# A change to a kernel

A Trainium2 kernel in raw Bass. Each change is traced through the code before it is run; then its result is given, and at the end why.

## The inputs

From the reference program:

~~~python
kernel_name = 'mk_gnn_preln_d1_gnn_r8_5a7bb6'
~~~

The reference program's inputs, by name, type and shape:

~~~text
x: float32 [12500, 16]
src: int32 [400000]
dst: int32 [400000]
edge_attr_8: float32 [400000, 8]
L0_gnn_edge_w: float32 [3, 8, 256]
L0_gnn_edge_b: float32 [3, 256]
L0_gnn_root_w: float32 [3, 16, 16]
L0_gnn_root_b: float32 [3, 16]
L0_gnn_bn_gamma: float32 [2, 16]
L0_gnn_bn_beta: float32 [2, 16]
L0_gnn_pred_w: float32 [16, 16]
L0_gnn_pred_b: float32 [16]
~~~

## The kernel

This version passes the check below. Parts that the changes do not touch are left out, as marked.

~~~python
from contextlib import ExitStack
import concourse.bass as bass
from concourse import mybir
P = 128
ALU = mybir.AluOpType
ACT = mybir.ActivationFunctionType
AX_X = mybir.AxisListType.X
F32 = mybir.dt.float32
F32R = mybir.dt.float32r
I16 = mybir.dt.int16
I32 = mybir.dt.int32
TILES = 25
PICKED = 8
FETCHED = TILES - PICKED
FOLD = 4
FOLD_BITS = 2
BANKS = 4
SLOTS = 5
PAIR = 2
CUT = 7
HALF = PICKED // 2
KEYS = 3
TURNS = 3
WIN = 112
NODE_P = 125
ROOM = 3
SUB = 4
EPS = 1e-5
CREDIT = SLOTS
def gnn_kernel(nc, x, src, dst, edge_attr, edge_w, edge_b, root_w, root_b, gamma, beta, pred_w, pred_b, out):
    N, D = x.shape
    E, F = edge_attr.shape
    L = edge_w.shape[0]
    FD = F * D
    GE = P * TILES
    G = E // GE
    BODIES = G // SLOTS
    PER = N // NODE_P
    CHUNKS = PER // SUB
    CN = NODE_P * SUB
    WINDOWS = -(-N // WIN)
    assert E == G * GE and G == BODIES * SLOTS and FD == P and D * (F + 1) <= 512
    assert N == NODE_P * PER and PER == CHUNKS * SUB and CHUNKS % SLOTS == 0 and CN <= 512
    FINE = -(-N // (P * FOLD))
    SELW = FINE * D
    assert SELW <= 512
    table = nc.dram_tensor("node_table", [N, D], F32, kind="Internal").ap()
    keys = nc.dram_tensor("edge_keys", [G * PICKED, P], I16, kind="Internal").ap()
    def parts(a, tail=""):
        v = a.rearrange(f"(g e) {tail} -> g e {tail}", g=G)
        return [w.rearrange(f"g (p j) {tail} -> g p j {tail}", p=P)
                for w in (v[:, 0:P * FETCHED], v[:, P * FETCHED:GE])]
# ... lines 53 to 56 left out
    with ExitStack() as ctx:
        def sb(name, shape, dt=F32):
            return ctx.enter_context(nc.sbuf_tensor(name, shape, dt))
        def ps(name, shape):
            return ctx.enter_context(nc.psum_tensor(name, shape, F32))
        def sem(name):
            return ctx.enter_context(nc.semaphore(name))
        idx = [sb(f"idx{u}", [P, FETCHED], I32) for u in range(SLOTS)]
        ea = [sb(f"ea{u}", [P, TILES, F]) for u in range(SLOTS)]
        xp = [sb(f"xp{i}", [P, TILES, D + FD]) for i in range(PAIR)]
# ... lines 67 to 70 left out
        xg = [sb(f"xg{u}", [P, TILES, D]) for u in range(SLOTS)]
# ... lines 72 to 79 left out
        nodes_raw, nodes_cut = (t[:].rearrange("p a b -> p (a b)")[:, 0:FOLD * SELW]
                                .rearrange("p (k f d) -> p k f d", k=FOLD, d=D) for t in xp)
        dst_rel = sb("dst_rel", [P, G, TILES])
        base_i = sb("base_i", [P, G], I32)
        far_i = sb("far_i", [P, 1], I32)
        scratch = xp[1][:].rearrange("p a b -> p (a b)")
        GP = G * PICKED
        assert PICKED == 2 * HALF and FOLD == 1 << FOLD_BITS and 3 * GP + PICKED * P // 2 <= TILES * (D + FD) and G <= P
        src_pick = scratch[:, 0:GP].bitcast(I32).rearrange("p (g j) -> p g j", g=G)
        src_int = scratch[:, GP:2 * GP].bitcast(I32).rearrange("p (g j) -> p g j", g=G)
        key_f = scratch[:, 2 * GP:3 * GP].rearrange("p (g j) -> p g j", g=G)
        key16 = scratch[0:G, 3 * GP:3 * GP + PICKED * P // 2].bitcast(I16).rearrange("q (c p) -> q c p", p=P)
        agg = sb("agg", [D, N + WIN])
        rows = sb("rows", [NODE_P, PER, D])
        x_nm = xp[0][0:NODE_P, :, :].rearrange("p a b -> p (a b)")[:, 0:PER * D].rearrange("p (m d) -> p m d", d=D)
        stage = [cut_room[0:NODE_P, 0, u * SUB * D:(u + 1) * SUB * D].rearrange("p (a b) -> p a b", b=D)
                 for u in range(SLOTS)]
# ... lines 97 to 111 left out
        low_id_i = sb("low_id_i", [P, FOLD], I32)
        col = sb("col", [P, P])
        row = sb("row", [P, 1])
        ident = sb("ident", [P, P])
        eps = sb("eps", [P, 1])
        z = sb("z", [WIN, D + FD])
        z_lower = sb("z_lower", [WIN, D + FD])
        zT = sb("zT", [P, WIN])
        zxT = sb("zxT", [D, WIN])
        low_p = col_i[:, 0:G].bitcast(F32)
        low_a = sb("low_a", [P, G])
# ... lines 123 to 131 left out
        bn_m = sb("bn_m", [D, 2])
        bn_d = sb("bn_d", [D, 1])
        bn_r = sb("bn_r", [D, 1])
        bn_a = sb("bn_a", [D, 1])
        bn_t = sb("bn_t", [D, 1])
        bn_b = sb("bn_b", [D, 1])
        bn_diag = sb("bn_diag", [D, 2 * D])
        far_idx = sb("far_idx", [P, TILES], I32)
        far_ea = sb("far_ea", [P, TILES, F])
        far_rel = sb("far_rel", [P, TILES])
        far_col = sb("far_col", [P, 1])
        far_col_i = sb("far_col_i", [P, 1], I32)
        bank = [ps(f"bank{i}", [P, 512]) for i in range(8)]
        p_z, p_agg = bank[0][0:WIN, 0:D + FD], bank[2][0:D, 0:WIN]
        p_parts = bank[0][0:WIN, 0:2 * (D + FD)]
        p_zT, p_zxT = bank[1][:, 0:WIN], bank[1][0:D, WIN:2 * WIN]
        p_sel = [bank[3 + i][:, 0:SELW] for i in range(BANKS)]
        p_t = [bank[i][0:NODE_P, 0:SUB * D].rearrange("p (m d) -> p m d", d=D) for i in range(TURNS)]
        p_norm = bank[6][0:NODE_P, 0:2 * D]
        p_r = [bank[i][0:D, 0:CN].rearrange("d (m p) -> d m p", m=SUB) for i in range(TURNS, 2 * TURNS)]
        s_const = sem("const_loaded")
        s_dst = sem("dst_loaded")
        s_iota = sem("iota_done")
        s_v = sem("vector_step")
        s_base = sem("base_step")
        s_baseT = sem("base_step_of_tensor")
        s_flag = sem("flag_ready")
        s_ident = sem("ident_ready")
        s_var = sem("variance_ready")
        s_std = sem("std_ready")
        s_rows = sem("rows_ready")
        s_table = sem("table_written")
        s_w = sem("weights_set")
        s_stats = sem("chunk_stats")
        s_bn = sem("norm_ready")
        s_first = sem("chunk_in_agg")
        s_stage = sem("chunk_staged")
# ... lines 169 to 174 left out
        s_node = sem("chunk_done")
        s_idx = [sem(f"edges_loaded{u}") for u in range(SLOTS)]
        s_gath = [sem(f"gathered{u}") for u in range(SLOTS)]
        s_src = sem("picked_sources_loaded")
        s_keyf = sem("keys_in_float")
        s_keyT = sem("keys_transposed")
        s_key16 = sem("keys_in_int16")
        s_keyd = sem("keys_written")
        s_key = [sem(f"keys_loaded{u}") for u in range(SLOTS)]
        s_nload = sem("nodes_loaded")
        s_tail = sem("tail_cleared")
        s_split = sem("upper_parts_ready")
        s_nodes = sem("nodes_split")
        s_dist = sem("distances_ready")
        s_low = sem("low_onehot_ready")
        s_pick = sem("tile_picked")
        s_taken = sem("pick_taken")
        s_xg = sem("picks_summed")
        s_xc = sem("rows_copied")
        s_hot = sem("onehot_ready")
        s_prod = sem("products_ready")
        s_seg = sem("segments_summed")
        s_cut = sem("products_cut")
        s_upper = sem("upper_parts_set")
        s_lower = sem("lower_parts_set")
        s_zl = sem("lower_sums_copied")
        s_z = sem("sums_joined")
        s_T = sem("sums_transposed")
        s_zT = sem("transposed_copied")
        s_mm = sem("messages_ready")
        s_add = sem("messages_added")
        s_x = sem("x_loaded")
        s_out = sem("output_written")
        s_mark = sem("wait_passed")
        s_fgo = sem("far_group_begun")
        s_fload = sem("far_edges_loaded")
        s_fgath = sem("far_gathered")
        s_fprod = sem("far_products_ready")
        s_fv = sem("far_vector_step")
        s_fhot = sem("far_onehot_ready")
# ... lines 215 to 221 left out
        def chunk_of(c):
            return agg[:, 0:N].rearrange("d (p m) -> d m p", m=PER)[:, bass.ds(c * SUB, SUB), :]
        def bodies(eng):
            yield 0, True, False
            with eng.Fori(1, BODIES - 1) as b:
                yield b, False, False
            yield BODIES - 1, False, True
        def node_chunks(eng, n0):
            with eng.Fori(0, CHUNKS // SLOTS) as cb:
                for u in range(SLOTS):
                    yield cb * SLOTS + u, u, n0 + cb * SLOTS + u
        def apart(eng):
            eng.sem_inc(s_mark, 1)
        FAR = WINDOWS - 1
        def farthest(eng):
            eng.wait_ge(s_flag, 1)
            return eng.value_load(far_i[0:1, 0:1], min_val=0, max_val=N)
        @block.sync
        def _(sp):
# ... lines 241 to 247 left out
            sp.dma_start(pw[:], pred_w).then_inc(s_const, 16)
            sp.dma_start(pb[:], pred_b[None, :].to_broadcast([NODE_P, D])).then_inc(s_const, 16)
            def write_table(layer):
                sp.wait_ge(s_rows, layer + 1)
                sp.dma_start(table.rearrange("(p m) d -> p m d", m=PER), rows[:]).then_inc(s_table, 16)
                sp.wait_ge(s_table, layer * 16 + 16)
                sp.wait_ge(s_tail, layer + 1)
                whole = N // P
                by_block = table[0:whole * P, :].rearrange("(m p) d -> p m d", p=P)
                for k in range(FOLD):
                    count = len(range(k, whole, FOLD))
                    sp.dma_start(nodes_raw[:, k, 0:count, :], by_block[:, k::FOLD, :]).then_inc(s_nload, 16)
                sp.dma_start(nodes_raw[0:N - whole * P, whole % FOLD, whole // FOLD, :],
                             table[whole * P:N, :]).then_inc(s_nload, 16)
            def load_far(layer):
                with sp.Fori(0, G) as g:
                    n = layer * G + g
                    sp.wait_ge(s_fgo, n + 1)
                    for cols, of_src, of_ea in ((cols_f, src_f, ea_f), (cols_p, src_p, ea_p)):
                        sp.dma_start(far_idx[:, cols], of_src[bass.ds(g, 1), :, :]
                                     .rearrange("g p j -> (g p) j")).then_inc(s_fload, 16)
                        sp.dma_start(far_ea[:, cols, :], of_ea[bass.ds(g, 1), :, :, :]
                                     .rearrange("g p j f -> (g p) j f")).then_inc(s_fload, 16)
            def load_edges(layer, b, u):
                sp.wait_ge(s_prod, layer * G + b * SLOTS + (u + 1))
                g = bass.ds(b * SLOTS + u, 1)
                sp.dma_start(idx[u][:], src_f[g, :, :].rearrange("g p j -> (g p) j")).then_inc(s_idx[u], 16)
                sp.dma_start(ea[u][:, cols_f, :], ea_f[g, :, :, :]
                             .rearrange("g p j f -> (g p) j f")).then_inc(s_idx[u], 16)
                sp.dma_start(ea[u][:, cols_p, :], ea_p[g, :, :, :]
                             .rearrange("g p j f -> (g p) j f")).then_inc(s_idx[u], 16)
            def load_keys(layer, b, u):
                sp.wait_ge(s_keyd, 16)
                sp.wait_ge(s_low, (layer * G + b * SLOTS) * 2 + (2 * u + 2 * CREDIT - 2))
                sp.dma_start(
                    key[u % KEYS][:].rearrange("p t e -> p (t e)"),
                    keys[bass.ds((b * SLOTS + u) * PICKED, PICKED), :].rearrange("(a t) e -> a (t e)", a=1)
                    .to_broadcast([P, PICKED * P])).then_inc(s_key[u], 16)
            AHEAD = 2
            def load_others(layer):
                for u in range(AHEAD, SLOTS):
                    load_keys(layer, 0, u)
                with sp.Fori(1, BODIES) as b:
                    for u in range(SLOTS):
                        load_edges(layer, b, u)
                        load_keys(layer, b, u)
                far = farthest(sp)
                with sp.If(far > WIN - 1):
                    load_far(layer)
                sp.sem_inc(s_mark, 1)
# ... lines 298 to 316 left out
        def _(pool):
# ... lines 318 to 321 left out
            def gather_far(layer):
                with pool.Fori(0, G) as g:
                    pool.wait_ge(s_fload, (layer * G + g) * 64 + 64)
                    apart(pool)
                    for j in range(TILES):
                        pool.indirect_dma_start(
                            out=xp[0][:, j, 0:D], out_offset=None, in_=table[:, :],
                            in_offset=bass.IndirectOffsetOnAxis(ap=far_idx[:, j:j + 1], axis=0),
                        ).then_inc(s_fgath, 16)
            def gather(layer):
                pool.wait_ge(s_table, layer * 16 + 16)
                apart(pool)
                with pool.Fori(0, BODIES) as b:
                    for u in range(SLOTS):
                        pool.wait_ge(s_idx[u], (layer * BODIES + b) * 48 + 48)
                        pool.wait_ge(s_seg, layer * G + b * SLOTS + (u + 1))
                        apart(pool)
                        for j in range(FETCHED):
                            pool.indirect_dma_start(
                                out=xg[u][:, j, :], out_offset=None, in_=table[:, :],
                                in_offset=bass.IndirectOffsetOnAxis(ap=idx[u][:, j:j + 1], axis=0),
                            ).then_inc(s_gath[u], 16)
                far = farthest(pool)
                with pool.If(far > WIN - 1):
                    gather_far(layer)
                pool.sem_inc(s_mark, 1)
# ... lines 348 to 351 left out
        def _(dve):
            steps = [0]
            def step(ins):
                steps[0] += 1
                ins.then_inc(s_v, 1)
                dve.wait_ge(s_v, steps[0])
            dve.sem_inc(s_xg, 1)
            dve.sem_inc(s_dist, 1)
            for _ in range(2 * CREDIT):
                dve.sem_inc(s_low, 1)
            for _ in range(PICKED):
                dve.sem_inc(s_taken, 1)
            def clear_tail():
                nc.vector.memset(nodes_raw[:, :, N // (P * FOLD):FINE, :], 0.0).then_inc(s_tail, 1)
            for _ in range(CREDIT):
                dve.sem_inc(s_prod, 1)
                dve.sem_inc(s_add, 1)
                dve.sem_inc(s_node, 1)
            dve.wait_ge(s_iota, 2 + FOLD)
            nc.vector.tensor_scalar(low_id[:], low_id_i[:], -1.0, None, ALU.mult)
            nc.vector.memset(one[:], 1.0)
            nc.vector.tensor_copy(col[:], col_i[:])
            nc.vector.memset(eps[:], EPS)
            nc.vector.memset(agg[:, N:N + WIN], 0.0)
            step(nc.vector.tensor_copy(row[:], row_i[:]))
            nc.vector.tensor_scalar(ident[:], col[:], row[:, 0:1], None, ALU.is_equal).then_inc(s_ident, 1)
            dve.wait_ge(s_x, 16)
            step(nc.vector.tensor_reduce(ln_m[:], x_nm, AX_X, ALU.add))
            step(nc.vector.tensor_scalar(ln_m[:], ln_m[:], 1.0 / D, None, ALU.mult))
            ln_mb = ln_m[:].unsqueeze(2).to_broadcast([NODE_P, PER, D])
            step(nc.vector.tensor_tensor(rows[:], x_nm, ln_mb, ALU.subtract))
            squares = (spread[0:NODE_P, :, :, :].rearrange("p a b c -> p (a b c)")[:, 0:PER * D]
                       .rearrange("p (m d) -> p m d", d=D))
            step(nc.vector.tensor_tensor(squares, rows[:], rows[:], ALU.mult))
            nc.vector.tensor_reduce(ln_v[:], squares, AX_X, ALU.add).then_inc(s_var, 1)
            dve.wait_ge(s_std, 1)
            step(nc.vector.reciprocal(ln_r[:], ln_v[:]))
            ln_rb = ln_r[:].unsqueeze(2).to_broadcast([NODE_P, PER, D])
            step(nc.vector.tensor_tensor(rows[:], rows[:], ln_rb, ALU.mult))
            clear_tail()
            nc.vector.tensor_scalar(rows[:], rows[:], 0.0, None, ALU.max).then_inc(s_rows, 1)
            dve.wait_ge(s_src, 16)
            step(nc.vector.tensor_scalar(src_int, src_pick, 7 + FOLD_BITS, None, ALU.logical_shift_right))
            step(nc.vector.tensor_copy(fine[:].rearrange("p (g j) -> p g j", g=G), src_int))
            step(nc.vector.tensor_scalar(src_int, src_pick, P * FOLD - 1, None, ALU.bitwise_and))
            nc.vector.tensor_copy(key_f, src_int).then_inc(s_keyf, 1)
            for c in range(PICKED):
                dve.wait_ge(s_keyT, c + 1)
                nc.vector.tensor_copy(key16[:, c, :], bank[c % 2][0:G, 0:P]).then_inc(s_key16, 1)
            dve.wait_ge(s_dst, 32)
            step(nc.vector.tensor_copy(dst_rel[:], dst_rel[:].bitcast(I32)))
# ... lines 403 to 405 left out
            dve.wait_ge(s_baseT, 1)
            step(nc.vector.tensor_reduce(low_c[:], bank[0][0:G, 0:P], AX_X, ALU.min))
            nc.vector.tensor_scalar(low_d[:], ident[0:G, 0:G], low_c[:], None, ALU.mult).then_inc(s_base, 1)
            dve.wait_ge(s_baseT, 2)
            nc.vector.tensor_copy(base_i[:], bank[1][:, 0:G])
            step(nc.vector.tensor_copy(low_a[:], bank[1][:, 0:G]))
            low_b = low_a[:].unsqueeze(2).to_broadcast([P, G, TILES])
            step(nc.vector.tensor_tensor(dst_rel[:], dst_rel[:], low_b, ALU.subtract))
            nc.vector.tensor_reduce(far_p[:], dst_rel[:].rearrange("p g j -> p (g j)"), AX_X,
                                    ALU.max).then_inc(s_base, 1)
            dve.wait_ge(s_baseT, 3)
            step(nc.vector.tensor_reduce(far_a[0:1, :], bank[0][0:1, 0:P], AX_X, ALU.max))
            nc.vector.tensor_copy(far_i[0:1, :], far_a[0:1, :]).then_inc(s_flag, 1)
            def set_weights(layer):
                nc.vector.tensor_copy(w_now[:], w_all[:, bass.ds(layer, 1), :].rearrange("p l o -> p (l o)"))
                nc.vector.tensor_copy(eb_now[:], eb_all[:, bass.ds(layer, 1), :].rearrange("p l o -> p (l o)"))
                nc.vector.tensor_copy(rw_now[:], rw_all[:, bass.ds(layer, 1), :].rearrange("p l o -> p (l o)")
                                      ).then_inc(s_w, 1)
            def root_sums(layer):
                for c, u, n in node_chunks(dve, layer * 2 * CHUNKS):
                    dve.wait_ge(s_root, n + (1 + CREDIT))
                    nc.vector.tensor_scalar(chunk_of(c), p_r[u % TURNS], rb_all[:, bass.ds(layer, 1)], None,
                                            ALU.add).then_inc(s_node, 1)
                dve.wait_ge(s_node, (layer * 2 + 1) * CHUNKS + CREDIT)
                apart(dve)
            def segments_far(layer):
                with dve.Fori(0, G) as g:
                    n = layer * G + g
                    done = n * (1 + 3 * FAR)
                    dve.sem_inc(s_fgo, 1)
                    nc.vector.tensor_copy(far_rel[:], dst_rel[:, bass.ds(g, 1), :].rearrange("p g j -> p (g j)"))
                    nc.vector.tensor_copy(far_col[:], low_a[:, bass.ds(g, 1)]).then_inc(s_fv, 1)
                    dve.wait_ge(s_fload, n * 64 + 64)
                    dve.wait_ge(s_fgath, n * (16 * TILES) + 16 * TILES)
                    products(xp[0], xp[0][:, :, 0:D], far_ea).then_inc(s_fprod, 1)
                    with dve.Fori(0, FAR) as w:
                        m = n * FAR + w
                        dve.wait_ge(s_fv, done + w * 3 + 1)
                        nc.vector.tensor_scalar(far_rel[:], far_rel[:], -float(WIN), None, ALU.add).then_inc(s_fv, 1)
                        nc.vector.tensor_scalar(far_col[:], far_col[:], float(WIN), float(N), ALU.add,
                                                ALU.min).then_inc(s_fv, 1)
                        dve.wait_ge(s_fv, done + w * 3 + 3)
                        onehots(hot[0], far_rel[:]).then_inc(s_fhot, 1)
                        nc.vector.tensor_copy(far_col_i[:], far_col[:]).then_inc(s_fv, 1)
                        dve.wait_ge(s_fv, done + w * 3 + 4)
                        apart(dve)
                        base = dve.value_load(far_col_i[0:1, 0:1], min_val=0, max_val=N)
                        here = agg[:, bass.ds(base, WIN)]
                        dve.wait_ge(s_fmm, m + 1)
                        nc.vector.tensor_tensor(here, here, p_agg, ALU.add).then_inc(s_fadd, 1)
                        dve.wait_ge(s_fadd, m + 1)
                        apart(dve)
            def onehots(buf, rel):
                return nc.vector.tensor_tensor(
                    buf[:], col[:, 0:WIN].unsqueeze(1).to_broadcast([P, TILES, WIN]),
                    rel.unsqueeze(2).to_broadcast([P, TILES, WIN]), ALU.is_equal)
            def products(buf, rows_of, features):
                xj = rows_of.unsqueeze(2).to_broadcast([P, TILES, F, D])
                ef = features[:].unsqueeze(3).to_broadcast([P, TILES, F, D])
                return nc.vector.tensor_tensor(
                    buf[:, :, D:D + FD].rearrange("p j (f d) -> p j f d", d=D), xj, ef, ALU.mult)
            def split_nodes(layer):
                dve.wait_ge(s_keyd, 16)
                dve.wait_ge(s_nload, (layer + 1) * (16 * (FOLD + 1)))
                nc.vector.tensor_scalar(nodes_cut.bitcast(I32), nodes_raw.bitcast(I32), -(1 << 12), None,
                                        ALU.bitwise_and).then_inc(s_split, 1)
                dve.wait_ge(s_split, layer + 1)
                nc.vector.tensor_copy(nodes[1][:], nodes_cut)
                nc.vector.tensor_tensor(nodes[0][:], nodes_raw, nodes_cut, ALU.subtract).then_inc(s_nodes, 1)
                dve.wait_ge(s_nodes, layer + 1)
            def compare_targets(layer, b, u):
                k = layer * G + b * SLOTS + u
                dve.wait_ge(s_seg, k + (CREDIT if u % SLOTS == 0 else CREDIT - 1))
                rel = dst_rel[:, bass.ds(b * SLOTS + u, 1), :].rearrange("p g j -> p (g j)")
                onehots(hot[u % SLOTS % PAIR], rel).then_inc(s_hot, 1)
            def take_picks(layer, b, u, half):
                k = layer * G + b * SLOTS + u
                t0, t1 = half * HALF, (half + 1) * HALF
                for t in range(t0, t1):
                    n = k * PICKED + t
                    dve.wait_ge(s_pick, n + (1 + PICKED))
                    if t == t0:
                        dve.wait_ge(s_xg, k * 2 + (half + 1))
                    nc.vector.scalar_tensor_tensor(
                        spread[:, t - t0, :, :].rearrange("p d f -> p f d"),
                        col[:, 0:FINE].unsqueeze(2).to_broadcast([P, FINE, D]),
                        fine[:, bass.ds((b * SLOTS + u) * PICKED + t, 1)],
                        p_sel[t % BANKS].rearrange("p (f d) -> p f d", d=D),
                        ALU.is_equal, ALU.mult).then_inc(s_taken, 1)
                dve.wait_ge(s_taken, k * PICKED + (t1 + PICKED))
                nc.vector.tensor_reduce(xg[u % SLOTS][:, FETCHED + t0:FETCHED + t1, :], spread[:, 0:t1 - t0, :, :],
                                        AX_X, ALU.add).then_inc(s_xg, 1)
            def multiply(layer, b, u):
                k = layer * G + b * SLOTS + u
                body = layer * BODIES + b
                dve.wait_ge(s_idx[u], body * 48 + 48)
                dve.wait_ge(s_gath[u], body * (16 * FETCHED) + 16 * FETCHED)
                dve.wait_ge(s_xg, k * 2 + 3)
                dve.wait_ge(s_seg, k + (CREDIT if u == 0 else CREDIT - 1))
                products(xp[u % PAIR], xg[u][:], ea[u]).then_inc(s_prod, 1)
            def cut_upper(layer, b, u):
                k = layer * G + b * SLOTS + u
                dve.wait_ge(s_xc, k + 1)
                dve.wait_ge(s_prod, k + (1 + CREDIT))
                nc.vector.tensor_scalar(xcut.bitcast(I32), xp[u % PAIR][:, 0:CUT, :].bitcast(I32), -(1 << 12), None,
                                        ALU.bitwise_and).then_inc(s_cut, 1)
            def take_lower(layer, b, u):
                k = layer * G + b * SLOTS + u
                dve.wait_ge(s_cut, k + 1)
                dve.wait_ge(s_seg, k + CREDIT)
                nc.vector.tensor_tensor(xparts[:, :, 1, :], xp[u % PAIR][:, 0:CUT, :], xcut,
                                        ALU.subtract).then_inc(s_lower, 1)
            def join(k):
                dve.wait_ge(s_zl, k + 1)
                nc.vector.tensor_tensor(z[:], z_lower[:], p_z, ALU.add).then_inc(s_z, 1)
            def add(layer, b, u):
                k = layer * G + b * SLOTS + u
                base = dve.value_load(base_i[0:1, bass.ds(b * SLOTS + u, 1)], min_val=0, max_val=N - 1)
                here = agg[:, bass.ds(base, WIN)]
                dve.wait_ge(s_mm, k + 1)
                dve.wait_ge(s_add, k + CREDIT)
                nc.vector.tensor_tensor(here, here, p_agg, ALU.add).then_inc(s_add, 1)
            def segments(layer):
                take_picks(layer, 0, 0, 0)
                take_picks(layer, 0, 0, 1)
                for b, first, last in bodies(dve):
                    for u in range(SLOTS):
                        another = not (last and u == SLOTS - 1)
                        early = (u + 1) % SLOTS != 0
                        multiply(layer, b, u)
                        if not (first and u == 0):
                            join(layer * G + b * SLOTS + u - 1)
                        if another:
                            take_picks(layer, b, u + 1, 0)
                        cut_upper(layer, b, u)
                        take_lower(layer, b, u)
                        if another:
                            if early:
                                compare_targets(layer, b, u + 1)
                            take_picks(layer, b, u + 1, 1)
                        if not (first and u == 0):
                            add(layer, b, u - 1)
                        if another and not early:
                            compare_targets(layer, b, u + 1)
                join(layer * G + (G - 1))
                add(layer, BODIES - 1, SLOTS - 1)
                dve.wait_ge(s_add, layer * G + (G + CREDIT))
                apart(dve)
                far = farthest(dve)
                with dve.If(far > WIN - 1):
                    segments_far(layer)
                dve.sem_inc(s_mark, 1)
            dve.wait_ge(s_const, 8 * 16)
            set_weights(0)
            compare_targets(0, 0, 0)
            split_nodes(0)
            root_sums(0)
            BN_STEPS = 6
            with dve.Fori(0, L - 1) as layer:
                segments(layer)
                taken = [0]
                def link(ins):
                    taken[0] += 1
                    ins.then_inc(s_v, 1)
                    dve.wait_ge(s_v, layer * BN_STEPS + (steps[0] + taken[0]))
                dve.sem_inc(s_sum, 1)
                clear_tail()
                for c, u, n in node_chunks(dve, (layer * 2 + 1) * CHUNKS):
                    nc.vector.bn_stats(bn_s[:, bass.ds(c, 1), :].rearrange("d c s -> d (c s)"),
                                       agg[:, bass.ds(c * CN, CN)]).then_inc(s_stats, 1)
                    dve.wait_ge(s_root, n + (1 + CREDIT))
                    nc.vector.tensor_copy(rows[:, bass.ds(c * SUB, SUB), :], p_t[u % TURNS]).then_inc(s_node, 1)
                dve.wait_ge(s_stats, layer * CHUNKS + CHUNKS)
# ... lines 579 to 590 left out
                dve.wait_ge(s_norm, layer + 1)
                dve.wait_ge(s_node, (layer * 2 + 2) * CHUNKS + CREDIT)
                apart(dve)
                scale, shift = (p_norm[:, i * D:(i + 1) * D].unsqueeze(1).to_broadcast([NODE_P, PER, D])
                                for i in range(2))
                link(nc.vector.tensor_tensor(rows[:], rows[:], scale, ALU.mult))
                link(nc.vector.tensor_tensor(rows[:], rows[:], shift, ALU.add))
                assert taken[0] == BN_STEPS
                nc.vector.tensor_scalar(rows[:], rows[:], 0.0, None, ALU.max).then_inc(s_rows, 1)
                compare_targets(layer + 1, 0, 0)
# ... lines 601 to 605 left out
            for c, u, n in node_chunks(dve, (2 * L - 1) * CHUNKS):
                dve.wait_ge(s_root, n + (1 + CREDIT))
                nc.vector.tensor_tensor(rows[:, bass.ds(c * SUB, SUB), :], p_t[u % TURNS],
                                        x_nm[:, bass.ds(c * SUB, SUB), :], ALU.add).then_inc(s_node, 1)
            dve.wait_ge(s_node, 2 * L * CHUNKS + CREDIT)
            nc.vector.tensor_tensor(rows[:], rows[:], pb[:].unsqueeze(1).to_broadcast([NODE_P, PER, D]),
                                    ALU.add).then_inc(s_rows, 1)
        @block.scalar
        def _(act):
# ... lines 615 to 621 left out
            with act.Fori(0, CHUNKS // SLOTS) as cb:
                for u in range(SLOTS):
                    c = cb * SLOTS + u
                    nc.scalar.activation(stage[u], rows[:, bass.ds(c * SUB, SUB), :], ACT.Copy).then_inc(s_stage, 1)
                for u in range(SLOTS):
                    c = cb * SLOTS + u
                    act.wait_ge(s_chT, cb * SLOTS + (u + 1))
                    nc.scalar.activation(chunk_of(c), p_r[u % TURNS], ACT.Copy).then_inc(s_first, 1)
            act.wait_ge(s_key16, PICKED)
            act.dma_start(keys.rearrange("(c q) p -> q c p", q=G), key16).then_inc(s_keyd, 16)
            act.wait_ge(s_first, CHUNKS)
            def normed(number, function=ACT.Relu, **norm):
                for c, u, n in node_chunks(act, number * CHUNKS):
                    act.wait_ge(s_root, n + 1)
                    nc.scalar.activation(hT[u][:], chunk_of(c), function, **norm).then_inc(s_hT, 1)
            normed(0)
            def copy_lower(k):
                act.wait_ge(s_seg, k + (1 + CREDIT))
                nc.scalar.activation(z_lower[:], p_parts[:, D + FD:], ACT.Copy).then_inc(s_zl, 1)
            def copy_upper(k):
                act.wait_ge(s_cut, k + 1)
                nc.scalar.activation(xparts[:, :, 0, :], xcut, ACT.Copy).then_inc(s_upper, 1)
            def copy_transposed(s_trans, count, s_copied):
                act.wait_ge(s_trans, count)
                nc.scalar.activation(zT[:], p_zT, ACT.Copy)
                nc.scalar.activation(zxT[:], p_zxT, ACT.Copy).then_inc(s_copied, 1)
            def copy_segments_far(layer):
                with act.Fori(0, G) as g:
                    with act.Fori(0, FAR) as w:
                        m = (layer * G + g) * FAR + w
                        act.wait_ge(s_fseg, m + 1)
                        nc.scalar.activation(z[:], p_z, ACT.Copy).then_inc(s_fz, 1)
                        copy_transposed(s_fT, m + 1, s_fzT)
            def compare_keys(layer, b, u, half):
                body = layer * BODIES + b + u // SLOTS
                k = layer * G + b * SLOTS + u
                u = u % SLOTS
                tiles = slice(half * HALF, (half + 1) * HALF)
                act.wait_ge(s_key[u], body * 16 + 16)
                act.wait_ge(s_pick, k * PICKED + (half + 1) * HALF)
                before = k * (4 * FOLD) + half * 2 * FOLD
                act.wait_ge(s_dist, before + 1)
                for f in range(FOLD):
                    nc.scalar.activation(distance[f][:], key[u % KEYS][:, tiles, :], ACT.Abs,
                                         bias=low_id[:, f:f + 1]).then_inc(s_dist, 1)
                for f in range(FOLD):
                    act.wait_ge(s_dist, before + f + 2)
                    nc.scalar.activation(low_hot[:, f, tiles, :], distance[f][:], ACT.Relu,
                                                bias=one[:], scale=-1.0).then_inc(s_dist, 1)
                act.wait_ge(s_dist, before + 2 * FOLD + 1)
                act.sem_inc(s_low, 1)
            def copy_rows(layer, b, u):
                k = layer * G + b * SLOTS + u
                act.wait_ge(s_gath[u], (layer * BODIES + b) * (16 * FETCHED) + 16 * FETCHED)
                act.wait_ge(s_xg, k * 2 + 3)
                act.wait_ge(s_seg, k + (CREDIT if u == 0 else CREDIT - 1))
                nc.scalar.activation(xp[u % PAIR][:, :, 0:D], xg[u][:], ACT.Copy).then_inc(s_xc, 1)
            def copy_segments(layer):
                for u, half in ((0, 0), (0, 1), (1, 0), (1, 1)):
                    compare_keys(layer, 0, u, half)
                for b, first, last in bodies(act):
                    for u in range(SLOTS):
                        k = layer * G + b * SLOTS + u
                        if not (first and u == 0):
                            copy_lower(k - 1)
                        copy_rows(layer, b, u)
                        if not (first and u == 0):
                            copy_transposed(s_T, k, s_zT)
                        copy_upper(k)
                        if not (last and u >= SLOTS - 2):
                            compare_keys(layer, b, u + 2, 0)
                            compare_keys(layer, b, u + 2, 1)
                copy_lower(layer * G + (G - 1))
                copy_transposed(s_T, (layer + 1) * G, s_zT)
                far = farthest(act)
                with act.If(far > WIN - 1):
                    copy_segments_far(layer)
                act.sem_inc(s_mark, 1)
            with act.Fori(0, L - 1) as layer:
                copy_segments(layer)
                act.wait_ge(s_sum, layer + 1)
                normed(layer * 2 + 1, ACT.Copy)
                act.wait_ge(s_var, layer + 2)
                nc.scalar.activation(bn_d[:], bn_m[:, 1:2], ACT.Sqrt, bias=eps[0:D, :]).then_inc(s_std, 1)
                act.wait_ge(s_bn, layer + 1)
                normed(layer * 2 + 2, bias=bn_b[:], scale=bn_a[:])
            copy_segments(L - 1)
            act.wait_ge(s_bn, L)
            normed(2 * L - 1)
        @block.tensor
        def _(pe):
            for _ in range(PICKED):
                pe.sem_inc(s_pick, 1)
            for _ in range(CREDIT):
                pe.sem_inc(s_root, 1)
                pe.sem_inc(s_seg, 1)
            pe.wait_ge(s_ident, 1)
            with pe.Fori(0, CHUNKS // SLOTS) as cb:
                for u in range(SLOTS):
# ... lines 721 to 723 left out
                    for m in range(SUB):
                        last = nc.tensor.transpose(p_r[u % TURNS][:, m, :], stage[u][:, m, :],
                                                   ident[0:NODE_P, 0:NODE_P])
                    last.then_inc(s_chT, 1)
            pe.wait_ge(s_keyf, 1)
            flat = key_f.rearrange("p g j -> p (g j)")
            for c in range(PICKED):
                if c >= 2:
                    pe.wait_ge(s_key16, c - 1)
                nc.tensor.transpose(bank[c % 2][0:G, 0:P], flat[:, c * G:(c + 1) * G], ident[:]).then_inc(s_keyT, 1)
            pe.wait_ge(s_key16, PICKED)
            pe.wait_ge(s_base, 1)
            nc.tensor.transpose(bank[0][0:G, 0:P], low_p[:], ident[:]).then_inc(s_baseT, 1)
            pe.wait_ge(s_base, 2)
            nc.tensor.matmul(bank[1][:, 0:G], ones[0:G, :], low_d[:], start=True, stop=True).then_inc(s_baseT, 1)
            pe.wait_ge(s_base, 3)
            nc.tensor.transpose(bank[0][0:1, 0:P], far_p[:], ident[:]).then_inc(s_baseT, 1)
            pe.wait_ge(s_first, CHUNKS)
            def root_products(layer):
                pe.wait_ge(s_w, layer + 1)
                apart(pe)
                for c, u, n in node_chunks(pe, layer * 2 * CHUNKS):
                    pe.wait_ge(s_hT, n + 1)
                    pe.wait_ge(s_node, n + (CREDIT - 1))
                    apart(pe)
                    nc.tensor.matmul(p_r[u % TURNS], rw_now[:], hT[u][:], start=True, stop=True).then_inc(s_root, 1)
            root_products(0)
            def sum_tiles(products, onehots):
                for j in (*range(CUT - 1), *range(CUT, TILES), CUT - 1):
                    ends = dict(start=j == 0, stop=j == CUT - 1)
                    if j < CUT:
                        last = nc.tensor.matmul(p_parts, onehots[:, j, :],
                                                xparts[:, j, :, :].rearrange("p a b -> p (a b)"), **ends)
                    else:
                        nc.tensor.matmul(p_z, onehots[:, j, :].bitcast(F32), products[:, j, :], **ends)
                return last
            def sum_tiles_far(products, onehots):
                for j in range(TILES):
                    last = nc.tensor.matmul(p_z, onehots[:, j, :].bitcast(F32), products[:, j, :],
                                            start=j == 0, stop=j == TILES - 1)
                return last
            def transpose_sums():
                nc.tensor.transpose(p_zT, z[:, D:D + FD], ident[0:WIN, 0:WIN])
                return nc.tensor.transpose(p_zxT, z[:, 0:D], ident[0:WIN, 0:WIN])
            def messages():
                nc.tensor.matmul(p_agg, w_now[:], zT[:], start=True, stop=False)
                return nc.tensor.matmul(p_agg, eb_now[:], zxT[:], start=False, stop=True)
            def segment_sums_far(layer):
                with pe.Fori(0, G) as g:
                    pe.wait_ge(s_fprod, layer * G + g + 1)
                    apart(pe)
                    with pe.Fori(0, FAR) as w:
                        m = (layer * G + g) * FAR + w
                        pe.wait_ge(s_fhot, m + 1)
                        sum_tiles_far(xp[0], hot[0]).then_inc(s_fseg, 1)
                        pe.wait_ge(s_fz, m + 1)
                        transpose_sums().then_inc(s_fT, 1)
                        pe.wait_ge(s_fzT, m + 1)
                        messages().then_inc(s_fmm, 1)
            def pick(layer, b, u, t):
                k = layer * G + b * SLOTS + u
                if t % HALF == 0:
                    pe.wait_ge(s_low, k * 2 + (t // HALF + 1 + 2 * CREDIT))
                before = t - BANKS if t >= BANKS else max(range(t, PICKED, BANKS)) - PICKED
                pe.wait_ge(s_taken, k * PICKED + (before + 1 + PICKED))
                for f in range(FOLD):
                    for i in (1, 0):
                        last = nc.tensor.matmul(
                            p_sel[t % BANKS], low_hot[:, f, t, :],
                            nodes[i][:, f, :, :].rearrange("p f d -> p (f d)"),
                            start=(f, i) == (0, 1), stop=(f, i) == (FOLD - 1, 0))
                last.then_inc(s_pick, 1)
            def transposes_of(k):
                pe.wait_ge(s_z, k + 1)
                transpose_sums().then_inc(s_T, 1)
            def messages_of(k):
                pe.wait_ge(s_zT, k + 1)
                pe.wait_ge(s_add, k + CREDIT)
                messages().then_inc(s_mm, 1)
            def segment_sums(layer):
                pe.wait_ge(s_nodes, layer + 1)
                apart(pe)
                pe.wait_ge(s_node, (layer * 2 + 1) * CHUNKS + CREDIT)
                apart(pe)
                for t in range(PICKED):
                    pick(layer, 0, 0, t)
                for b, first, last in bodies(pe):
                    for u in range(SLOTS):
# ... lines 812 to 820 left out
                        pe.wait_ge(s_xc, k + 1)
                        pe.wait_ge(s_prod, k + (1 + CREDIT))
                        pe.wait_ge(s_upper, k + 1)
                        pe.wait_ge(s_lower, k + 1)
                        sum_tiles(xp[u % PAIR], hot[u % PAIR]).then_inc(s_seg, 1)
                transposes_of(layer * G + (G - 1))
                messages_of(layer * G + (G - 1))
# ... lines 828 to 831 left out
            with pe.Fori(0, L - 1) as layer:
                segment_sums(layer)
                for c, u, n in node_chunks(pe, (layer * 2 + 1) * CHUNKS):
                    pe.wait_ge(s_hT, n + 1)
                    pe.wait_ge(s_node, n + (CREDIT - 1))
                    apart(pe)
                    for m in range(SUB):
                        last = nc.tensor.transpose(p_t[u % TURNS][:, m, :], hT[u][:, m, :], ident[0:D, 0:D])
                    last.then_inc(s_root, 1)
                pe.wait_ge(s_diag, layer + 1)
                apart(pe)
# ... lines 843 to 845 left out
            for c, u, n in node_chunks(pe, (2 * L - 1) * CHUNKS):
                pe.wait_ge(s_hT, n + 1)
                pe.wait_ge(s_node, n + (CREDIT - 1))
                apart(pe)
                for m in range(SUB):
                    last = nc.tensor.matmul(p_t[u % TURNS][:, m, :], hT[u][:, m, :], pw[:], start=True, stop=True)
                last.then_inc(s_root, 1)
def kernel(**inputs):
    import numpy as _np
# ... lines 855 to 866 left out
    for name, a in laid.items():
        a = _np.ascontiguousarray(a)
        arrays[f"in_{name}"] = a
        args.append(nc.dram_tensor(f"in_{name}", a.shape, _mybir.dt.from_np(a.dtype), kind="ExternalInput").ap())
    o = nc.dram_tensor("out_x", w["x"].shape, _mybir.dt.float32, kind="ExternalOutput").ap()
# ... lines 872 to 875 left out
~~~

## The check

Each version is built for the chip and then run in the instruction-level simulator with its race detector on. The run must end, and the outputs must be finite and agree with the reference within bounds. A version can fail by a data race, a semaphore race, a deadlock, NaN or inf, wrong values, a read of memory that it has not written, or a refusal by the build. The simulator fills memory that was never written with NaN and refuses most reads of bytes that still belong to an earlier tile.

## Change 1, to the kernel above

~~~diff
--- before.py
+++ after.py
@@ -147,6 +147,10 @@
         p_zT, p_zxT = bank[1][:, 0:WIN], bank[1][0:D, WIN:2 * WIN]
         p_sel = [bank[3 + i][:, 0:SELW] for i in range(BANKS)]
         p_t = [bank[i][0:NODE_P, 0:SUB * D].rearrange("p (m d) -> p m d", d=D) for i in range(TURNS)]
+        WIDE = TILES * F
+        assert PAIR * WIDE + WIN <= 512
+        p_ea = [bank[7][:, i * WIDE:(i + 1) * WIDE].rearrange("p (j f) -> p j f", f=F) for i in range(PAIR)]
+        p_col = bank[7][:, PAIR * WIDE:PAIR * WIDE + WIN]
         p_norm = bank[6][0:NODE_P, 0:2 * D]
         p_r = [bank[i][0:D, 0:CN].rearrange("d (m p) -> d m p", m=SUB) for i in range(TURNS, 2 * TURNS)]
         s_const = sem("const_loaded")
@@ -191,6 +195,8 @@
         s_taken = sem("pick_taken")
         s_xg = sem("picks_summed")
         s_xc = sem("rows_copied")
+        s_ea = sem("features_in_psum")
+        s_col = sem("columns_in_psum")
         s_hot = sem("onehot_ready")
         s_prod = sem("products_ready")
         s_seg = sem("segments_summed")
@@ -374,6 +380,7 @@
             nc.vector.memset(eps[:], EPS)
             nc.vector.memset(agg[:, N:N + WIN], 0.0)
             step(nc.vector.tensor_copy(row[:], row_i[:]))
+            nc.vector.tensor_copy(p_col, col[:, 0:WIN]).then_inc(s_col, 1)
             nc.vector.tensor_scalar(ident[:], col[:], row[:, 0:1], None, ALU.is_equal).then_inc(s_ident, 1)
             dve.wait_ge(s_x, 16)
             step(nc.vector.tensor_reduce(ln_m[:], x_nm, AX_X, ALU.add))
@@ -437,7 +444,7 @@
                     nc.vector.tensor_copy(far_col[:], low_a[:, bass.ds(g, 1)]).then_inc(s_fv, 1)
                     dve.wait_ge(s_fload, n * 64 + 64)
                     dve.wait_ge(s_fgath, n * (16 * TILES) + 16 * TILES)
-                    products(xp[0], xp[0][:, :, 0:D], far_ea).then_inc(s_fprod, 1)
+                    products(xp[0], xp[0][:, :, 0:D], far_ea[:]).then_inc(s_fprod, 1)
                     with dve.Fori(0, FAR) as w:
                         m = n * FAR + w
                         dve.wait_ge(s_fv, done + w * 3 + 1)
@@ -457,11 +464,11 @@
                         apart(dve)
             def onehots(buf, rel):
                 return nc.vector.tensor_tensor(
-                    buf[:], col[:, 0:WIN].unsqueeze(1).to_broadcast([P, TILES, WIN]),
+                    buf[:], p_col.unsqueeze(1).to_broadcast([P, TILES, WIN]),
                     rel.unsqueeze(2).to_broadcast([P, TILES, WIN]), ALU.is_equal)
             def products(buf, rows_of, features):
                 xj = rows_of.unsqueeze(2).to_broadcast([P, TILES, F, D])
-                ef = features[:].unsqueeze(3).to_broadcast([P, TILES, F, D])
+                ef = features.unsqueeze(3).to_broadcast([P, TILES, F, D])
                 return nc.vector.tensor_tensor(
                     buf[:, :, D:D + FD].rearrange("p j (f d) -> p j f d", d=D), xj, ef, ALU.mult)
             def split_nodes(layer):
@@ -498,11 +505,11 @@
             def multiply(layer, b, u):
                 k = layer * G + b * SLOTS + u
                 body = layer * BODIES + b
-                dve.wait_ge(s_idx[u], body * 48 + 48)
+                dve.wait_ge(s_ea, k + 1)
                 dve.wait_ge(s_gath[u], body * (16 * FETCHED) + 16 * FETCHED)
                 dve.wait_ge(s_xg, k * 2 + 3)
                 dve.wait_ge(s_seg, k + (CREDIT if u == 0 else CREDIT - 1))
-                products(xp[u % PAIR], xg[u][:], ea[u]).then_inc(s_prod, 1)
+                products(xp[u % PAIR], xg[u][:], p_ea[u % PAIR]).then_inc(s_prod, 1)
             def cut_upper(layer, b, u):
                 k = layer * G + b * SLOTS + u
                 dve.wait_ge(s_xc, k + 1)
@@ -555,6 +562,7 @@
                 with dve.If(far > WIN - 1):
                     segments_far(layer)
                 dve.sem_inc(s_mark, 1)
+            dve.wait_ge(s_col, 1)
             dve.wait_ge(s_const, 8 * 16)
             set_weights(0)
             compare_targets(0, 0, 0)
@@ -676,7 +684,15 @@
                 act.wait_ge(s_xg, k * 2 + 3)
                 act.wait_ge(s_seg, k + (CREDIT if u == 0 else CREDIT - 1))
                 nc.scalar.activation(xp[u % PAIR][:, :, 0:D], xg[u][:], ACT.Copy).then_inc(s_xc, 1)
+            def copy_features(layer, b, u):
+                body = layer * BODIES + b + u // SLOTS
+                k = layer * G + b * SLOTS + u
+                u = u % SLOTS
+                act.wait_ge(s_idx[u], body * 48 + 48)
+                act.wait_ge(s_prod, k + (CREDIT if u == 0 else CREDIT - 1))
+                nc.scalar.activation(p_ea[u % PAIR], ea[u][:], ACT.Copy).then_inc(s_ea, 1)
             def copy_segments(layer):
+                copy_features(layer, 0, 0)
                 for u, half in ((0, 0), (0, 1), (1, 0), (1, 1)):
                     compare_keys(layer, 0, u, half)
                 for b, first, last in bodies(act):
@@ -688,6 +704,8 @@
                         if not (first and u == 0):
                             copy_transposed(s_T, k, s_zT)
                         copy_upper(k)
+                        if not (last and u == SLOTS - 1):
+                            copy_features(layer, b, u + 1)
                         if not (last and u >= SLOTS - 2):
                             compare_keys(layer, b, u + 2, 0)
                             compare_keys(layer, b, u + 2, 1)
~~~

### Trace

1. The hunks, in order.
- PSUM names: `WIDE = TILES * F`, two `p_ea` views and `p_col`, all in `bank[7]`.
- Semaphores `s_ea` and `s_col`.
- Vector start: `tensor_copy(p_col, col[:, 0:WIN])` increments `s_col`.
- `segments_far` passes `far_ea[:]`.
- `onehots` reads `p_col`; `products` takes a view.
- `multiply` waits on `s_ea` instead of `s_idx[u]` and reads `p_ea[u % PAIR]`.
- A wait `s_col >= 1` before `set_weights(0)`.
- Scalar: new `copy_features`, called once before the first key compares and once after each `copy_upper(k)` except the last of a layer.

2. Shapes. `assert PAIR * WIDE + WIN <= 512` gives 50F + 112 <= 512, so F <= 8. With F*D = 128 and D*(F+1) <= 512, F = 8 and D = 16 fit: WIDE = 200, `p_ea[0]` at columns 0..199, `p_ea[1]` at 200..399, `p_col` at 400..511. The sum is exactly 512 fp32, one 2 KiB bank. No printed line other than the new ones uses `bank[7]`: `p_sel` takes 3..6, `p_t` 0..2, `p_r` 3..5, `p_norm` 6. No new allocation is made, since all eight banks already existed.

3. Operand legality. `onehots` has `p_col` from PSUM and `rel` from SBUF; `products` has `xg` from SBUF and `p_ea` from PSUM. The Trainium skill's PSUM page allows a Vector instruction one PSUM tensor input, and each has one. The new PSUM writes are fp32, a 4-byte dtype, by Vector and Scalar. All legal.

4. First writers. Is `col` complete when `p_col` is copied? `tensor_copy(col[:], col_i[:])` precedes `step(... row ...)`, whose wait passes only after row's completion on the same strict FIFO engine. `dve.wait_ge(s_col, 1)` stands before the first `compare_targets(0, 0, 0)`. `p_ea` is read only behind `s_ea >= k + 1`, and increment k+1 is the copy for group k. No unwritten bytes are read.

5. Buffer reuse of `p_ea`. `s_prod` starts at 5, and product j leaves it at j + 6. `copy_features` for slot u > 0 waits k + 4, so product k-2 is done. For k=2, slot 2, buffer 0: product 0 is the last reader, 6 is reached, closed. For k=5, slot 0, buffer 0: slot 4 (k=4) also used buffer 0; the wait is k + 5 = 10, which product 4 gives. `u = u % SLOTS` runs before that test, so u+1 = 5 becomes 0 and picks CREDIT. For k=6, slot 1, buffer 1: last reader k=3, wait 10 covers product 4. Closed.

6. Dropped wait in `multiply`. `ea[u]` is now read by Scalar behind `s_idx[u] >= body*48 + 48`. Its refill in `load_edges` waits `s_prod` at k + 1, meaning product k-5, which itself waited for `s_ea` k-4, so the Scalar read has ended. `idx[u]` is covered by Pool's own wait. Closed.

7. Can the new Scalar wait close a cycle? Copy for k+1 needs edges k+1. In `load_others` they follow `load_keys` for k, which needs `s_low` at 2k + 8, i.e. compares through k-2. Scalar has done compares through k+1 by then. Edge refill k+1 also needs product k-4, already past, as `copy_upper(k)` needed `s_cut` k+1. Vector's `multiply(k+1)` waits on a copy that needs only `cut_upper(k)`. The very first edge loads are partly in left-out lines; gathers already need them. No cycle appears.

8. Bank 7 is shared by Scalar writes and Vector reads. The skill's PSUM page says two engines at once on one bank and quadrant collide even at disjoint columns, so order per bank is needed. First pair: can `copy_features(k+1)` overlap `products` of k? Scalar has just passed `act.wait_ge(s_cut, k + 1)`, and `cut_upper(k)` waited for `s_prod >= k + 6`. Product k is complete. Ordered. Product k+1 waits for `s_ea`. Ordered.

9. Second pair: `copy_features(k+1)` against `compare_targets(k+1)`, which reads `p_col`. Take k=1, u=1. Vector after `cut_upper(1)`: `take_lower` (waits `s_cut`, `s_seg`), then `compare_targets(2)` waiting `s_seg >= 2 + 4 = 6`, i.e. segment 0. Scalar after `s_cut >= 2`: `copy_upper(1)`, then `copy_features(2)` waiting on `s_idx[2]` and `s_prod >= 6`, long met. Does anything make Vector wait for the copy? `s_ea >= 3` is waited only in `multiply(2)`, after the compare. Does anything make the copy wait for the compare? `s_hot` is not waited by Scalar in the printed code, and `s_prod` 6 is product 0. The two are unordered.

10. Do they meet in time? Both branches leave the same `s_cut` increment. `take_lower` handles 7*144 = 1008 fp32 elements, about 1.1 to 1.2 us at 0.96 GHz; `copy_upper` handles the same 1008 at 1.2 GHz plus fixed cost, about 1.0 to 1.1 us. Then Scalar writes 200 columns for roughly 0.35 us while Vector starts a 25*112 = 2800 element read of `p_col`, near 3 us. They fall almost on top of each other, all 128 partitions on both sides.

11. Slot 4, k=4: the compare of k=5 comes after `add` and waits `s_seg >= 10`, segment 4, which needs `s_upper` 5. That is `copy_upper(4)`, not the feature copy behind it. Also unordered, though further apart in time.

12. The printed design elsewhere keeps banks apart: `join` reads bank 0 only after `s_zl`, Scalar's read of the same bank. The new code lacks such an edge for bank 7. The left-out tensor lines cannot add one, since neither Vector's nor Scalar's printed waits between the pair refer to them.

13. Weighing: sizes, operands, buffer parity, first writes and waits all close. What remains is the Scalar write of `p_ea` beside the Vector read of `p_col` in bank 7, unordered in nearly every group. The bytes are disjoint, so values would stay right in a model without banks; a detector that tracks banks should report a conflict in the first body. The forecast is a data race by PSUM bank conflict.

Verdict before the run: it fails with a data race (chance of passing: 17 in 100).

### Result

The version failed with a data race.

~~~text
PsumBankConflict: PSUM bank conflict (core 0): DVE READ(bank7) and the earlier Activation WRITE(bank7) both use PSUM bank 7, partitions 0-31, and nothing orders them: the earlier instruction is Activation instruction #116 and engine DVE is only synchronized with Activation instructions through #114.
Prior Instruction I-5446 : ACT Activation wait:S[products_ready]>=R[Activation_tmp_5292] out=[dt.float32@bank7_set+200:[[512, 128], [1, 200]]] in=[dt.float32@ea1_set:[[200, 128], [1, 200]], 0, 1, 0] func=ActivationFunctionType.Copy  update:S[features_in_psum]++1
Current Instruction I-1750 : DVE TensorTensor wait:S[segments_summed]>=R[DVE_tmp_1712] out=[dt.float32r@hot1_set:[[2800, 128], [1, 2800]]] in=[dt.float32@bank7_set+400:[[512, 128], [0, 25], [1, 112]], dt.float32@dst_rel_set+25:[[3125, 128], [1, 25], [0, 112]]] op=AluOpType.is_equal  update:S[onehot_ready]++1
~~~

## Trying a fix

Step 9 found this. In the message, Activation writes `ea1` to bank 7 at +200, group 1's features, while DVE reads `p_col` at +400 for group 1's one-hots in `hot1`. DVE knows Activation only through #114, not #116. The copy must wait for its own group's compare.

~~~diff
--- before.py
+++ after.py
@@ -691,4 +691,5 @@
                 act.wait_ge(s_idx[u], body * 48 + 48)
                 act.wait_ge(s_prod, k + (CREDIT if u == 0 else CREDIT - 1))
+                act.wait_ge(s_hot, k + 1)
                 nc.scalar.activation(p_ea[u % PAIR], ea[u][:], ACT.Copy).then_inc(s_ea, 1)
             def copy_segments(layer):
~~~

`s_hot` starts at 0, so `k + 1` means compare k is complete, across layers too. Compare k+1 follows `multiply` k on Vector, which waits for copy k, so both directions close; the `p_col` write is covered as well. The new risk is a cycle: compare k+1 needs picks of k+1 and, at slot 4, segment k, whose Scalar inputs all precede the copy. The left-out tensor lines likely keep that order. Chance of passing: 86 in 100.

The patched version passed the check.

The run confirms that `act.wait_ge(s_hot, k + 1)` orders the pair and brings no deadlock; the patched version was not run on a chip. It cures the fault and keeps the whole change. It gives up the overlap of the feature copy with its group's compare, and later Scalar work queues behind that wait. "must wait" is too strong: the compare could wait for the copy instead, provided that the first compare of a layer moves below `root_sums`. Scalar runs `normed` before that copy, and with more than five chunks `normed` needs `root_sums`, so in the printed order such a wait would deadlock. The forecast guessed at left-out tensor lines.

## Why change 1 failed

The rule is from the message, and the Trainium skill's PSUM page agrees: two engines on one bank and quadrant must be ordered, even at disjoint columns. Before the change, Vector read `col` and `ea` from SBUF, where no bank rule applies. A chip would be harmed too if the two overlap: the page reports `PSUM_COLLISION`, status 1004, and mostly wrong data for the reader, here the compare (this kernel on a chip: not run).

The trace in hindsight. The forecast of the first run was right. Step 9 decided it. It worked group 2; the message names group 1, same pattern.

Step 12 is false in "neither Vector's nor Scalar's printed waits between the pair refer to them": `compare_targets` waits on `s_seg`, which Tensor's `sum_tiles` increments. For group 1 that wait is 5, met by credits, so it orders nothing. This step leaned on left-out Tensor lines.

Step 7 is false in "needs only `cut_upper(k)`": the copy also waits on `s_idx[u]` and `s_prod`, and queues behind `copy_transposed`. No cycle follows, and the patched version, whose copy waits on `s_hot` as well, ran to its end.

Step 10's timing is an estimate; the report rests on missing order. The result settles the doubt whether banks are tracked.

To carry over. When a second engine starts reading or writing a PSUM bank, list every access by other engines to the same bank and 32-partition quadrant, including reads of constants parked in other columns, and find a wait or a chain of waits that orders each pair; a wait that guards only the written columns is not enough.
